# A change to a kernel

A Trainium2 kernel in Tile for eight cores. Each change is traced through the code before it is run; then its result is given, and at the end why.

## The inputs

From the reference program:

~~~python
kernel_name = 'mk_cond_seq_d2_seqx_r4_787b85'
~~~

The reference program's inputs, by name, type and shape, before any split over the cores:

~~~text
x: bfloat16 [2, 1024, 288]
cond_1152: bfloat16 [2, 288]
L0_cond_W_qkv: bfloat16 [288, 864]
L0_cond_b_qkv: bfloat16 [864]
L0_cond_W_proj: bfloat16 [288, 288]
L0_cond_b_proj: bfloat16 [288]
L0_cond_W_fc1: bfloat16 [288, 1152]
L0_cond_b_fc1: bfloat16 [1152]
L0_cond_W_fc2: bfloat16 [1152, 288]
L0_cond_b_fc2: bfloat16 [288]
L0_cond_W_ada: bfloat16 [288, 1728]
L0_cond_b_ada: bfloat16 [1728]
L1_cond_w_adaln: bfloat16 [288, 1728]
L1_cond_b_adaln: bfloat16 [1728]
L1_cond_w_qkv: bfloat16 [288, 864]
L1_cond_b_qkv: bfloat16 [864]
L1_cond_w_proj: bfloat16 [288, 288]
L1_cond_b_proj: bfloat16 [288]
L1_cond_w_gate: bfloat16 [288, 4]
L1_cond_w1: bfloat16 [4, 288, 1152]
L1_cond_b1: bfloat16 [4, 1152]
L1_cond_w2: bfloat16 [4, 1152, 288]
L1_cond_b2: bfloat16 [4, 288]
~~~

## The kernel

This version passes the check below.

~~~python
import concourse.bass as bass
import concourse.tile as tile
from concourse import mybir
from concourse.libnrt import PhysicalAddress, logical_to_physical_core_id
from concourse.masks import make_identity
F32 = mybir.dt.float32
F16 = mybir.dt.float16
BF16 = mybir.dt.bfloat16
ACTF = mybir.ActivationFunctionType
OP = mybir.AluOpType
AX = mybir.AxisListType
PSUM = bass.MemoryType.PSUM
SHIFT = 30.0
QS = 18 ** -0.5
KV_V = 512
KV_W = 512 + 304
GELU = ACTF.Gelu_apprx_tanh
LOOK = 2
def input_shard_spec():
    return {"x": ("core_a", ("core_b", "hbm"), None), "cond_1152": ("core_a", None)}
def chip_peers(arm):
    node = arm.node_id_4
    base = arm.logical % 128 - arm.logical % 8
    addr = [PhysicalAddress.from_phys(logical_to_physical_core_id(base + r, node, trn_type="TRN2"))
            for r in range(8)]
    return arm.logical % 8, addr
def kk(k):
    return 97 if k == 2 else 96
def kernel(tc, ins, outs):
    nc = tc.nc
    with tc.tile_pool(name="w", bufs=1) as W, tc.tile_pool(name="act", bufs=1) as A, \
            tc.tile_pool(name="tmp", bufs=3) as T, \
            tc.tile_pool(name="ps_s", bufs=2, space=PSUM) as PS, \
            tc.tile_pool(name="ps_o", bufs=1, space=PSUM) as PO, \
            tc.tile_pool(name="ps_m", bufs=2, space=PSUM) as PM:
        with tc.manual_schedule(engines={mybir.EngineType.PE, mybir.EngineType.Activation, mybir.EngineType.DVE,
                                        mybir.EngineType.Pool}):
            Kernel(tc, nc, ins, outs[0], W, A, T, PS, PO, PM).run()
class Kernel:
    def __init__(self, tc, nc, ins, out, W, A, T, PS, PO, PM):
        self.tc, self.nc, self.ins, self.out = tc, nc, ins, out
        self.W, self.A, self.T, self.PS, self.PO, self.PM = W, A, T, PS, PO, PM
        self.gate_dep = None
        self.last_gelu = None
    def mps(self, dt=F32, n=512):
        return self.PM.tile([128, n], dt, name="ps_m", tag="m")
    def order(self, later, earlier, sync=False):
        self.tc.add_manual_dep(
            later.ins, earlier.ins.name,
            mybir.DependencyInfo(mybir.DependencyClass.Sync if sync else mybir.DependencyClass.NoSync,
                                 mybir.DependencyReason.DATA), reason="order")
    def dma(self, eng, out, in_):
        d = eng.dma_start(out=out, in_=in_)
        if self.gate_dep is not None:
            self.order(d, self.gate_dep, sync=True)
        return d
    def load_aug(self, eng, name, w, b, n, tag=None):
        t = self.W.tile([97, 3, n], BF16, name=name, tag=tag or name)
        self.dma(eng, t[0:96, :, :], w.rearrange("(k p) n -> p k n", p=96))
        self.dma(eng, t[96:97, 2, :], b)
        return t
    def load_qkv(self, l, w, b, engs):
        self.dma(engs[0], self.qkv_w[l][0:96], w.rearrange("(k p) n -> p k n", p=96))
        self.dma(engs[1], self.qkv_w[l][96:97, 2, 576:864], b[None, 576:864])
        with self.nc.allow_non_contiguous_dma(reason="16 short runs per bias row"):
            for i in range(2):
                self.dma(engs[1], self.wqk[l][96:97, 2, i, :, :].rearrange("p q (h d) -> p (q h) d", d=32)[:, :, 0:18],
                         b[None, 288 * i:288 * (i + 1)].rearrange("o (h d) -> o h d", d=18))
    def clear_qk(self, l, eng):
        w = self.wqk[l]
        eng.memset(w[:], 0.0)
        for i, v in enumerate((-SHIFT / QS, 1.0)):
            eng.memset(w[96:97, 2, i, :, :].rearrange("p q (h d) -> p (q h) d", d=32)[:, :, 18:19], v)
    def pad_qk(self, l, engs):
        w, src = self.wqk[l], self.qkv_w[l]
        for n, (i, q) in enumerate((i, q) for i in range(2) for q in range(4)):
            engs[n % len(engs)].tensor_copy(
                w[0:96, :, i, q, :].rearrange("p k (h d) -> p k h d", d=32)[:, :, :, 0:18],
                src[0:96, :, i * 288 + q * 72:i * 288 + (q + 1) * 72].rearrange("p k (h d) -> p k h d", d=18))
    def act_set_exp(self):
        p = self.nc.scalar.preload_act_table_set("exp_and_others")
        if self.last_gelu is not None:
            self.order(p, self.last_gelu)
    def ln_stats(self, src):
        nc, T = self.nc, self.T
        st = T.tile([128, 6], F32, name="st", tag="st")
        mv = T.tile([128, 2], F32, name="mv", tag="mv")
        rs = T.tile([128, 1], F32, name="rs", tag="rs")
        nc.vector.bn_stats(st[:], src)
        nc.vector.bn_aggr(mv[:], st[:])
        nc.vector.tensor_scalar(rs[:], mv[:, 1:2], 1e-6, None, OP.add)
        nc.gpsimd.tensor_tensor(rs[:], rs[:], self.mhalf[:], OP.pow)
        return mv, rs
    def ln_apply(self, src, xh, mr):
        self.nc.vector.tensor_scalar(xh, src, mr[0][:, 0:1], mr[1][:], OP.subtract, OP.mult)
    def transposes(self, xh):
        ps = self.PM.tile([96, 3, 128], F16, name="ps_t", tag="m")
        for c in range(3):
            self.nc.tensor.transpose(ps[:, c, :], xh[:, c * 96:(c + 1) * 96], self.ident[:])
        return ps
    def modulate(self, ps, hT, ss, o, act_help):
        nc = self.nc
        for c in range(3):
            if act_help:
                nc.scalar.activation(hT[0:96, c, :], ps[:, c, :], ACTF.Identity,
                                     bias=ss[:, o + c:o + c + 1], scale=ss[:, o + 3 + c:o + 4 + c])
            else:
                nc.vector.tensor_scalar(hT[0:96, c, :], ps[:, c, :],
                                        ss[:, o + 3 + c:o + 4 + c], ss[:, o + c:o + c + 1], OP.mult, OP.add)
    def warm(self, n):
        ps = self.mps()
        for _ in range(n):
            self.nc.tensor.matmul(ps[:], lhsT=self.zero[:, 0:128], rhs=self.zero[:], start=True, stop=True)
    def new_hT(self, name):
        t = self.A.tile([97, 3, 128], F16, name=name)
        self.nc.vector.memset(t[96:97, 2, :], 1.0)
        return t
    def ada_cols(self, l, o):
        nc = self.nc
        w = self.ada_w[l]
        ss = self.ss[l]
        ps = self.mps()
        for jj in range(2):
            j = jj + o // 2
            for c in range(3):
                for k in range(3):
                    nc.tensor.matmul(ps[0:96, jj * 3 + c:jj * 3 + c + 1],
                                     lhsT=w[0:kk(k), k, j * 288 + c * 96:j * 288 + c * 96 + 96],
                                     rhs=self.sc[0:kk(k), k:k + 1], start=(k == 0), stop=(k == 2))
        nc.vector.tensor_copy(ss[:, o:o + 3], ps[0:96, 0:3])
        nc.vector.tensor_scalar(ss[:, o + 3:o + 6], ps[0:96, 3:6], 1.0, None, OP.add)
    def ada_gate(self, l, j):
        nc = self.nc
        ps = self.mps()
        for k in range(3):
            nc.tensor.matmul(ps[:, 0:288], lhsT=self.scb[0:kk(k), k, :],
                             rhs=self.ada_w[l][0:kk(k), k, j * 288:(j + 1) * 288], start=(k == 0), stop=(k == 2))
        gt = self.W.tile([128, 288], F32, name="g%d_%d" % (l, j), tag="g%d%d" % (l, j))
        nc.vector.tensor_copy(gt[:], ps[:, 0:288])
        return gt
    def k_proj(self, l, t, hT, eng=None):
        nc = self.nc
        ps = self.mps()
        for q in range(4):
            for k in range(3):
                nc.tensor.matmul(ps[:, q * 128:(q + 1) * 128], lhsT=self.wqk[l][0:kk(k), k, 1, q, :],
                                 rhs=hT[0:kk(k), k, :], start=(k == 0 and q == 0), stop=(k == 2),
                                 skip_group_check=True)
        if eng is nc.scalar:
            nc.scalar.copy(self.kv[l][t][0][:, 0:512], ps[:])
        else:
            nc.vector.tensor_copy(self.kv[l][t][0][:, 0:512], ps[:])
    def v_proj(self, l, t, hT):
        nc = self.nc
        ps = self.mps()
        for k in range(3):
            nc.tensor.matmul(ps[:, 0:288], lhsT=hT[0:kk(k), k, :], rhs=self.qkv_w[l][0:kk(k), k, 576:864],
                             start=(k == 0), stop=(k == 2))
        nc.vector.tensor_copy(self.kv[l][t][0][:, KV_V:].rearrange("p (h d) -> p h d", d=19)[:, :, 0:18],
                              ps[:, 0:288].rearrange("p (h d) -> p h d", d=18))
    def q_proj(self, l, t, hT, act_help):
        nc = self.nc
        for p in range(2):
            ps = self.mps()
            for i in range(2):
                for k in range(3):
                    nc.tensor.matmul(ps[:, i * 128:(i + 1) * 128], lhsT=self.wqk[l][0:kk(k), k, 0, 2 * p + i, :],
                                     rhs=hT[0:kk(k), k, :], start=(k == 0 and i == 0), stop=(k == 2),
                                     skip_group_check=True)
            for j in range(4):
                r = slice(32 * j, 32 * j + 32)
                dst, src = self.qm[t][r, j, 2 * p:2 * p + 2, :], ps[r, 0:256].rearrange("p (q n) -> p q n", n=128)
                if p == 1 and act_help:
                    nc.scalar.copy(dst, src)
                else:
                    nc.vector.tensor_copy(dst, src)
    def exchange(self, l, ts):
        tc = self.tc
        recv = [self.kv[l][t][j] for j in range(1, 4) for t in ts]
        with tc.collective(replica_groups=[list(range(8))], shared_outs=[t[:] for t in recv], sems=4) as cc:
            passed = cc.remote_sem_update_broadcast(cc.sems[3]).ins
            for arm in tc.SwitchCoreId([mybir.EngineType.Pool], n=512):
                r, addr = chip_peers(arm)
                for j in range(1, 4):
                    pa = addr[r - r % 4 + (r - j) % 4]
                    for t in ts:
                        cc.remote_dma(self.kv[l][t][j][:], self.kv[l][t][0][:], remote_sem=cc.sems[j - 1],
                                      pid=pa.pnc, routing_id=pa.rid, dma_engine_mask=0xffff)
            for j in range(1, 4):
                cc.wait_inc(cc.sems[j - 1], 16 * len(ts), acquire=[self.kv[l][t][j][:] for t in ts])
            cc.wait_inc(cc.sems[3], passed.remote_sem_inc(), acquire=[self.kv[l][ts[-1]][3][:]])
    def S(self, u):
        nc = self.nc
        l, qt, halves = self.units[u]
        sp = self.PS.tile([128, 2, 512], F32, name="s_ps", tag="s")
        for i, (q, (j, kt)) in enumerate(halves):
            nc.tensor.matmul(sp[:, i, :], lhsT=self.kv[l][kt][j][:, q * 128:(q + 1) * 128],
                             rhs=self.qm[qt][:, :, q, :], start=True, stop=True)
        pt = self.T.tile([128, 2, 512], BF16, name="pt", tag="pt", bufs=3)
        nc.scalar.activation(pt[:], sp[:], ACTF.Exp, scale=QS)
        self.pts[u] = pt
    def PV(self, u):
        nc = self.nc
        l, qt, halves = self.units[u]
        pt = self.pts.pop(u)
        n = self.seen.get((l, qt), 0)
        if n == 0:
            self.o_ps[l, qt] = self.PO.tile([128, 512], F32, name="o_ps%d" % qt, tag="o%d" % qt)
        o = self.o_ps[l, qt]
        last = None
        for i, (q, (j, kt)) in enumerate(halves):
            for jh in range(4):
                h = 4 * q + jh
                last = nc.tensor.matmul(
                    o[:, h * 19:(h + 1) * 19], lhsT=pt[:, i, jh * 128:(jh + 1) * 128],
                    rhs=self.kv[l][kt][j][:, KV_V + h * 19:KV_V + (h + 1) * 19],
                    start=(n == 0 and jh == 0 and i == 0), stop=(n == 15), skip_group_check=True)
        self.seen[l, qt] = n + 1
        return last
    def attn_out(self, l, t, xres, xo, wp):
        nc = self.nc
        ov = self.o_ps[l, t][:, 0:304].rearrange("p (h d) -> p h d", d=19)
        rec = self.T.tile([128, 16], F32, name="rec", tag="rec")
        osb = self.T.tile([128, 288], F16, name="osb", tag="osb", bufs=2)
        nc.vector.reciprocal(rec[:], ov[:, :, 18])
        nc.vector.tensor_tensor(osb[:].rearrange("p (h d) -> p h d", d=18), ov[:, :, 0:18],
                                rec[:, :, None].to_broadcast([128, 16, 18]), OP.mult)
        yield 1
        oT = self.oT[l][t]
        ps = self.PM.tile([72, 4, 128], F16, name="ps_t", tag="m")
        for c in range(4):
            nc.tensor.transpose(ps[:, c, :], osb[:, c * 72:(c + 1) * 72], self.ident[:])
        nc.vector.tensor_copy(oT[0:72, :, :], ps[:])
        yield 1
        ps = self.mps()
        for c in range(4):
            n = 73 if c == 3 else 72
            nc.tensor.matmul(ps[:, 0:288], lhsT=oT[0:n, c, :], rhs=wp()[0:n, c, :], start=(c == 0), stop=(c == 3))
        nc.vector.tensor_tensor(xo[:], ps[:, 0:288], xres, OP.add)
    def norm_T(self, src, hT, ss, o, fast, gap=3):
        xh = self.T.tile([128, 288], F16, name="xh", tag="xh")
        mr = self.ln_stats(src)
        self.ln_apply(src, xh[:], mr)
        yield 1 if fast else gap
        self.modulate(self.transposes(xh[:]), hT, ss, o, False)
        yield 1
    def fc1_group(self, ps, w1, chunks, hT):
        nc = self.nc
        for i, c in enumerate(chunks):
            for k in range(3):
                nc.tensor.matmul(ps[:, i * 128:(i + 1) * 128], lhsT=w1[0:kk(k), k, c * 128:(c + 1) * 128],
                                 rhs=hT[0:kk(k), k, :], start=(k == 0 and i % 4 == 0), stop=(k == 2),
                                 skip_group_check=True)
    def fc2(self, w2, b2, hm, ps):
        nc = self.nc
        nc.tensor.matmul(ps[:, 0:288], lhsT=self.ones[:], rhs=b2[:], start=True, stop=False)
        for c in range(9):
            nc.tensor.matmul(ps[:, 0:288], lhsT=hm[:, c, :], rhs=w2[:, c, :], start=False, stop=(c == 8))
    def chain0(self, t):
        nc, A, T = self.nc, self.A, self.T
        x2 = A.tile([128, 288], F32, name="x2_%d" % t)
        yield from self.attn_out(0, t, self.xt[:, t, :], x2, lambda: self.G["wp0"])
        h2T = self.new_hT("h2T0_%d" % t)
        yield from self.norm_T(x2[:], h2T, self.ss[0], 6, t == 1)
        hm = T.tile([128, 36, 128], F16, name="hmall", tag="hmall", bufs=2)[:, 0:9, :]
        if t == 0:
            for g in range(3):
                ps = self.mps()
                self.fc1_group(ps, self.fc1, range(3 * g, 3 * g + 3), h2T)
                nc.vector.tensor_copy(hm[:, 3 * g:3 * g + 3, :], ps[:, 0:384].rearrange("p (c n) -> p c n", n=128))
                yield 1
            self.last_gelu = nc.scalar.activation(hm[:], hm[:], GELU)
        else:
            for g in range(3):
                ps = self.mps()
                self.fc1_group(ps, self.fc1, range(3 * g, 3 * g + 3), h2T)
                self.last_gelu = nc.scalar.activation(hm[:, 3 * g:3 * g + 3, :],
                                                      ps[:, 0:384].rearrange("p (c n) -> p c n", n=128), GELU)
        self.act_set_exp()
        yield 1
        ps = self.mps()
        self.fc2(self.w2g, self.b2g, hm, ps)
        x3 = A.tile([128, 288], F32, name="x3_%d" % t)
        nc.vector.tensor_tensor(x3[:], ps[:, 0:288], x2[:], OP.add)
        self.x3[t] = x3
        hT = self.new_hT("hT1_%d" % t)
        yield from self.norm_T(x3[:], hT, self.ss[1], 0, True)
        self.k_proj(1, t, hT, nc.scalar if t == 1 else nc.vector)
        yield 1
        self.v_proj(1, t, hT)
        self.exchange(1, [t])
        yield 1
        self.q_proj(1, t, hT, True)
        yield 1
    def gating(self, hT):
        nc, T = self.nc, self.T
        lg = T.tile([128, 4], F32, name="lg", tag="lg")
        ps = self.mps()
        for k in range(3):
            nc.tensor.matmul(ps[:, 0:4], lhsT=hT[0:96, k, :], rhs=self.L1["gate"][:, k, :],
                             start=(k == 0), stop=(k == 2))
        nc.vector.tensor_copy(lg[:], ps[:, 0:4])
        cnt = T.tile([128, 4], F32, name="cnt", tag="cnt")
        cmp = T.tile([128, 4, 4], F32, name="cmp", tag="cmp")
        for j in range(4):
            lj = lg[:, j:j + 1]
            if j > 0:
                nc.vector.tensor_tensor(cmp[:, j, 0:j], lj.to_broadcast([128, j]), lg[:, 0:j], OP.is_gt)
            nc.vector.tensor_tensor(cmp[:, j, j:4], lj.to_broadcast([128, 4 - j]), lg[:, j:4], OP.is_ge)
        nc.vector.tensor_reduce(cnt[:], cmp[:].rearrange("p j e -> p e j"), AX.X, OP.add)
        sel = T.tile([128, 4], F32, name="sel", tag="sel")
        nc.vector.tensor_scalar(sel[:], cnt[:], 2.5, None, OP.is_lt)
        sl = T.tile([128, 4], F32, name="sl", tag="sl")
        nc.vector.tensor_tensor(sl[:], sel[:], lg[:], OP.mult)
        sm = T.tile([128, 1], F32, name="sm", tag="sm")
        nc.vector.tensor_reduce(sm[:], sl[:], AX.X, OP.add)
        d = T.tile([128, 4], F32, name="d", tag="d")
        nc.vector.tensor_scalar(d[:], lg[:], 2.0, sm[:], OP.mult, OP.subtract)
        nc.scalar.activation(d[:], d[:], ACTF.Tanh, scale=0.5)
        nc.vector.tensor_scalar(d[:], d[:], 0.5, 0.5, OP.mult, OP.add)
        cw = T.tile([128, 4], F32, name="cw", tag="cw")
        nc.vector.tensor_tensor(cw[:], d[:], sel[:], OP.mult)
        return cw
    def chain1(self, t, tail):
        nc, A, T, L1 = self.nc, self.A, self.T, self.L1
        x4 = A.tile([128, 288], F32, name="x4_%d" % t)
        yield from self.attn_out(1, t, self.x3[t][:], x4, lambda: self.G["wp1"])
        h2T = self.new_hT("h2T1_%d" % t)
        yield from self.norm_T(x4[:], h2T, self.ss[1], 6, tail)
        hm = T.tile([128, 36, 128], F16, name="hmall", tag="hmall", bufs=2)
        acc = A.tile([128, 288], F32, name="acc%d" % t)
        def out_expert(e):
            ps = self.mps()
            self.fc2(L1["w2"][e], L1["b2"][e], hm[:, 9 * e:9 * e + 9, :], ps)
            if e == 0:
                nc.vector.tensor_scalar(acc[:], ps[:, 0:288], cw[:, 0:1], None, OP.mult)
            else:
                nc.vector.scalar_tensor_tensor(acc[:], ps[:, 0:288], cw[:, e:e + 1], acc[:], OP.mult, OP.add)
        def group(ps, c0, c1):
            for i, c in enumerate(range(c0, c1)):
                for k in range(3):
                    nc.tensor.matmul(ps[:, i * 128:(i + 1) * 128],
                                     lhsT=L1["w1"][c // 9][0:kk(k), k, (c % 9) * 128:(c % 9 + 1) * 128],
                                     rhs=h2T[0:kk(k), k, :], start=(k == 0 and i % 4 == 0), stop=(k == 2),
                                     skip_group_check=True)
        def gelu(c0, c1, src):
            self.last_gelu = nc.scalar.activation(hm[:, c0:c1, :], src, GELU)
        cw = self.gating(h2T)
        yield 1
        c = 0
        while c < 36 and not self.attn_done:
            ps = self.mps()
            group(ps, c, c + 4)
            nc.vector.tensor_copy(hm[:, c:c + 4, :], ps[:].rearrange("p (c n) -> p c n", n=128))
            c += 4
            yield 2
        done = 0
        if c:
            gelu(0, c, hm[:, 0:c, :])
        while done < 4:
            if c < 36:
                n = min(8, 36 - c)
                ps = self.PS.tile([128, 1024], F32, name="s_ps", tag="s")
                group(ps, c, c + n)
                gelu(c, c + n, ps[:, 0:128 * n].rearrange("p (c n) -> p c n", n=128))
                c += n
                yield 1
            if 9 * (done + 1) <= c - 8 or c == 36:
                out_expert(done)
                done += 1
                yield 1
        fin = A.tile([128, 288], BF16, name="fin%d" % t)
        nc.vector.tensor_tensor(acc[:], acc[:], self.G["g1"][:], OP.mult)
        nc.vector.tensor_tensor(fin[:], acc[:], x4[:], OP.add)
        fall = A.tile([128, 8, 288], BF16, name="fall%d" % t)
        with self.tc.collective(replica_groups=[list(range(8))], shared_outs=[fall[:]], sems=1) as cc:
            inc = cc.remote_dma_broadcast_einops(fall[:], fin[:], remote_sem=cc.sems[0], repeat="R p f -> S p R f")
            cc.wait_inc(cc.sems[0], inc, acquire=[fall[:]])
        of = self.out.rearrange("b (r t p) c -> p (b r) t c", t=2, p=128)
        nc.sync.dma_start(out=of[:, :, t, :], in_=fall[:])
        yield 1
    def b2_rows(self, name):
        t = self.W.tile([128, 288], BF16, name=name)
        self.nc.gpsimd.memset(t[:], 0.0)
        return t
    def run(self):
        tc, nc, ins, W, A, T = self.tc, self.nc, self.ins, self.W, self.A, self.T
        p0, p1 = "L0_cond_", "L1_cond_"
        c_col = W.tile([96, 3], BF16, name="c_col")
        xt = self.xt = A.tile([128, 2, 288], BF16, name="xt")
        ada0 = W.tile([97, 3, 1728], BF16, name="ada0", tag="ada")
        self.ada_w = [ada0]
        self.qkv_w = [W.tile([97, 3, 864], BF16, name="qkv%d" % l) for l in range(2)]
        self.wqk = [W.tile([97, 3, 2, 4, 128], BF16, name="wqk%d" % l) for l in range(2)]
        self.ss = [W.tile([96, 12], F32, name="ss%d" % l) for l in range(2)]
        self.zero = W.tile([128, 512], F16, name="zero")
        self.mhalf = W.tile([128, 1], F32, name="mhalf")
        self.sc = W.tile([97, 3], F16, name="sc")
        self.qm = [A.tile([128, 4, 4, 128], F16, name="qm%d" % t) for t in range(2)]
        self.ident = W.tile([128, 128], F16, name="ident")
        wa = ins[p0 + "W_ada"].rearrange("(k p) n -> p k n", p=96)
        nc.sync.dma_start(out=xt[:], in_=ins["x"][0].rearrange("(t p) c -> p t c", p=128))
        with nc.allow_non_contiguous_dma(reason="tiny"):
            nc.scalar.dma_start(out=c_col[:], in_=ins["cond_1152"][0].rearrange("(k p) -> p k", p=96))
        nc.sync.dma_start(out=ada0[0:96, :, 0:576], in_=wa[:, :, 0:576])
        nc.scalar.dma_start(out=ada0[96:97, 2, :], in_=ins[p0 + "b_ada"][None, :])
        self.act_set_exp()
        nc.vector.memset(self.zero[:], 0.0)
        nc.vector.memset(self.mhalf[:], -0.5)
        nc.vector.memset(self.sc[:], 1.0)
        make_identity(nc, self.ident[:])
        hT = [self.new_hT("hT0_%d" % t) for t in range(2)]
        self.clear_qk(0, nc.vector)
        self.load_qkv(0, ins[p0 + "W_qkv"], ins[p0 + "b_qkv"], [nc.sync, nc.sync])
        nc.sync.dma_start(out=ada0[0:96, :, 576:1728], in_=wa[:, :, 576:1728])
        self.warm(9)
        nc.gpsimd.memset(self.qm[0][:], 0.0)
        xh = [T.tile([128, 288], F16, name="xh", tag="xh") for t in range(2)]
        ex = W.tile([96, 3], F32, name="ex")
        nc.scalar.activation(ex[:], c_col[:], ACTF.Exp, scale=-1.0)
        mr0 = self.ln_stats(xt[:, 0, :])
        nc.vector.tensor_scalar(ex[:], ex[:], 1.0, None, OP.add)
        nc.vector.reciprocal(ex[:], ex[:])
        nc.vector.tensor_tensor(self.sc[0:96, :], ex[:], c_col[:], OP.mult)
        mr1 = self.ln_stats(xt[:, 1, :])
        self.ln_apply(xt[:, 0, :], xh[0][:], mr0)
        self.ln_apply(xt[:, 1, :], xh[1][:], mr1)
        nc.gpsimd.memset(self.qm[1][:], 0.0)
        self.pad_qk(0, [nc.vector])
        self.ada_cols(0, 0)
        pt0 = [self.transposes(xh[t][:]) for t in range(2)]
        for t in range(2):
            self.modulate(pt0[t], hT[t], self.ss[0], 0, t == 1)
        self.scb = W.tile([97, 3, 128], F16, name="scb")
        nc.gpsimd.tensor_copy(self.scb[:], self.sc[:, :, None].to_broadcast([97, 3, 128]))
        self.kv = [[[A.tile([128, KV_W], F16, name="kv%d_%d_%d" % (l, t, j)) for j in range(4)]
                    for t in range(2)] for l in range(2)]
        for l in range(2):
            for t in range(2):
                nc.gpsimd.memset(self.kv[l][t][0][:, KV_V:], 1.0)
        self.oT = [[A.tile([73, 4, 128], F16, name="oT%d_%d" % (l, t)) for t in range(2)] for l in range(2)]
        self.ones = W.tile([128, 128], F16, name="ones")
        def load_proj(eng, l, w, b):
            t = W.tile([73, 4, 288], BF16, name="proj%d" % l)
            nc.gpsimd.memset(t[:], 0.0)
            self.dma(eng, t[0:72], w.rearrange("(k p) n -> p k n", p=72))
            self.dma(eng, t[72:73, 3, :], b)
            return t
        proj = [load_proj(nc.sync, 0, ins[p0 + "W_proj"], ins[p0 + "b_proj"][None, :])]
        self.fc1 = self.load_aug(nc.sync, "fc1", ins[p0 + "W_fc1"], ins[p0 + "b_fc1"][None, :], 1152)
        fc2 = W.tile([128, 9, 288], BF16, name="fc2")
        self.dma(nc.sync, fc2[:], ins[p0 + "W_fc2"].rearrange("(k p) n -> p k n", p=128))
        b2_0 = self.b2_rows("b2_0")
        self.dma(nc.sync, b2_0[0:1, :], ins[p0 + "b_fc2"][None, :])
        L1 = self.L1 = {}
        G = self.G = {}
        self.x3 = [None, None]
        self.w2g = W.tile([128, 9, 288], F16, name="w2g")
        self.b2g = W.tile([128, 288], F16, name="b2g")
        def fold_gate(l, g):
            wp = W.tile([73, 4, 288], F16, name="wp%d" % l)
            for c in range(4):
                nc.gpsimd.tensor_tensor(wp[:, c, :], proj[l][:, c, :], g[0:73, :], OP.mult)
            return wp
        def hook_load(last):
            self.gate_dep = last
            w = W.tile([97, 3, 1728], BF16, name="ada1", tag="ada")
            self.dma(nc.sync, w[0:96], ins[p1 + "w_adaln"].rearrange("(k p) n -> p k n", p=96))
            self.dma(nc.sync, w[96:97, 2, :], ins[p1 + "b_adaln"][None, :])
            self.ada_w.append(w)
            self.clear_qk(1, nc.gpsimd)
            self.load_qkv(1, ins[p1 + "w_qkv"], ins[p1 + "b_qkv"], [nc.sync, nc.sync])
            proj.append(load_proj(nc.sync, 1, ins[p1 + "w_proj"], ins[p1 + "b_proj"][None, :]))
            L1["gate"] = W.tile([96, 3, 4], BF16, name="wgate")
            self.dma(nc.sync, L1["gate"][:], ins[p1 + "w_gate"].rearrange("(k p) n -> p k n", p=96))
            L1["w1"], L1["w2"], L1["b2"] = [], [], []
            for e in range(4):
                L1["w1"].append(self.load_aug(nc.sync, "w1_%d" % e, ins[p1 + "w1"][e], ins[p1 + "b1"][e:e + 1], 1152))
                t = W.tile([128, 9, 288], BF16, name="w2_%d" % e)
                self.dma(nc.sync, t[:], ins[p1 + "w2"][e].rearrange("(k p) n -> p k n", p=128))
                L1["w2"].append(t)
                b2 = self.b2_rows("b2_1_%d" % e)
                self.dma(nc.sync, b2[0:1, :], ins[p1 + "b2"][e:e + 1])
                L1["b2"].append(b2)
        def gate_msa0(last):
            G["wp0"] = fold_gate(0, self.ada_gate(0, 2))
        def gate_mlp0(last):
            g = self.ada_gate(0, 5)
            nc.gpsimd.tensor_tensor(self.b2g[:], b2_0[:], g[:], OP.mult)
            for c in range(9):
                nc.gpsimd.tensor_tensor(self.w2g[:, c, :], fc2[:, c, :], g[:], OP.mult)
        def pad1(last):
            self.pad_qk(1, [nc.gpsimd])
        def gate_msa1(last):
            G["wp1"] = fold_gate(1, self.ada_gate(1, 2))
        def gate_mlp1(last):
            G["g1"] = self.ada_gate(1, 5)
        U = self.units = []
        quads = range(4)
        def both(l, qt, k0, k1):
            return [(l, qt, [(q, k0), (q, k1)]) for q in quads]
        def single(l, qt, k):
            return [(l, qt, [(q, k), (q + 1, k)]) for q in (0, 2)]
        U += both(0, 0, (0, 0), (0, 1)) + both(0, 1, (0, 0), (0, 1))
        for qt in range(2):
            for j in range(1, 4):
                U += both(0, qt, (j, 0), (j, 1))
        U += single(1, 0, (0, 0)) + single(1, 0, (1, 0)) + both(1, 0, (2, 0), (3, 0))
        U += single(1, 1, (0, 0)) + single(1, 1, (1, 0))
        U += single(1, 0, (0, 1)) + single(1, 0, (1, 1)) + both(1, 0, (2, 1), (3, 1))
        U += both(1, 1, (2, 0), (3, 0)) + both(1, 1, (0, 1), (1, 1)) + both(1, 1, (2, 1), (3, 1))
        self.pts, self.seen, self.o_ps = {}, {}, {}
        self.attn_done = False
        N = len(U)
        hooks = {1: lambda last: self.ada_cols(0, 6), 2: gate_msa0, 3: gate_mlp0, 4: hook_load, 14: pad1,
                 15: lambda last: self.ada_cols(1, 0), 17: lambda last: self.ada_cols(1, 6), 33: gate_msa1,
                 41: gate_mlp1}
        c00, c01 = self.chain0(0), self.chain0(1)
        c10, c11 = self.chain1(0, False), self.chain1(1, True)
        plan = [[c00, 19, 1], [c01, 31, 2], [c10, 51, 1]]
        need = {32: (c00, c01), 40: (c01, None)}
        self.k_proj(0, 0, hT[0])
        self.q_proj(0, 0, hT[0], True)
        self.k_proj(0, 1, hT[1], nc.scalar)
        self.S(0)
        self.S(1)
        self.v_proj(0, 0, hT[0])
        self.v_proj(0, 1, hT[1])
        self.exchange(0, [0, 1])
        self.q_proj(0, 1, hT[1], False)
        for l in range(2):
            for t in range(2):
                nc.gpsimd.memset(self.oT[l][t][:], 1.0)
        nc.gpsimd.memset(self.ones[:], 1.0)
        ahead = 2
        for u in range(N):
            while ahead < min(N, u + 3) and ahead not in need:
                self.S(ahead)
                ahead += 1
            last = self.PV(u)
            if u in hooks:
                hooks[u](last)
            for st in plan:
                if u >= st[1]:
                    for _ in range(st[2]):
                        st[1] = u
                        d = next(st[0], None)
                        if d is None:
                            st[1] = N
                            break
                        if d > 1:
                            st[1] = u + d
                            break
            if u + 1 in need:
                first, second = need.pop(u + 1)
                while next(first, None) is not None:
                    more = next(first, None)
                    if second is not None:
                        next(second, None)
                    if more is None:
                        break
                while ahead < min(N, u + 3) and ahead not in need:
                    self.S(ahead)
                    ahead += 1
        self.attn_done = True
        rest = [c11, c10]
        while rest:
            d = next(rest[0], None)
            if d is None:
                rest.pop(0)
            elif len(rest) > 1:
                for _ in range(d):
                    if next(rest[1], None) is None:
                        rest.pop(1)
                        break
~~~

## The check

Each version is built for the chip and then run in the instruction-level simulator with its race detector on. The run must end, and the outputs must be finite and agree with the reference within bounds. A version can fail by a data race, a semaphore race, a deadlock, NaN or inf, wrong values, a read of memory that it has not written, or a refusal by the build. The simulator fills memory that was never written with NaN and refuses most reads of bytes that still belong to an earlier tile. Tile gives a tile its slot at its first write; tiles of one tag take their slots in the order in which the code first writes them, while other ready work may be reordered; a deadlock over slots is found when the kernel is built.

## Change 1, to the kernel above

~~~diff
--- before.py
+++ after.py
@@ -11,6 +11,7 @@
 AX = mybir.AxisListType
 PSUM = bass.MemoryType.PSUM
 SHIFT = 30.0
+DEN_MIN, DEN_MAX = 1e-28, 1e30
 QS = 18 ** -0.5
 KV_V = 512
 KV_W = 512 + 304
@@ -217,28 +218,89 @@
                     start=(n == 0 and jh == 0 and i == 0), stop=(n == 15), skip_group_check=True)
         self.seen[l, qt] = n + 1
         return last
+    def range_check(self, l, t):
+        nc, T = self.nc, self.T
+        den = self.o_ps[l, t][:, 0:304].rearrange("p (h d) -> p h d", d=19)[:, :, 18]
+        low = T.tile([128, 16], F32, name="low", tag="low", bufs=2)
+        good = T.tile([128, 16], F32, name="good", tag="good", bufs=2)
+        cnt = T.tile([128, 1], F16, name="cntg", tag="cntg", bufs=2)
+        nc.vector.tensor_scalar(low[:], den, DEN_MIN, None, OP.is_ge)
+        nc.vector.scalar_tensor_tensor(good[:], den, DEN_MAX, low[:], OP.is_le, OP.mult)
+        with nc.allow_low_precision(reason="a count of at most 16 is exact in fp16"):
+            nc.vector.tensor_reduce(cnt[:], good[:], AX.X, OP.add)
+        return cnt
+    def range_flag(self, cnt):
+        nc = self.nc
+        ps = self.mps()
+        nc.tensor.matmul(ps[:, 0:1], lhsT=self.ones[:], rhs=cnt[:], start=True, stop=True)
+        flag = self.T.tile([1, 1], mybir.dt.int32, name="flag", tag="flag", bufs=2)
+        nc.vector.tensor_scalar(flag[:], ps[0:1, 0:1], 2047.5, None, OP.is_lt)
+        E = mybir.EngineType
+        return nc.values_load(flag[:], engines=[E.PE, E.Activation, E.DVE], min_val=0, max_val=1)
+    def true_max_attention(self, l, t):
+        nc, T = self.nc, self.T
+        o = self.o_ps[l, t]
+        first = True
+        for h in range(16):
+            q, jh = h // 4, h % 4
+            sp = self.PS.tile([128, 8, 128], F32, name="s_ps", tag="s")
+            for i in range(8):
+                nc.tensor.matmul(sp[:, i, :], lhsT=self.qm[t][:, jh, q, :],
+                                 rhs=self.kv[l][i % 2][i // 2][:, q * 128:(q + 1) * 128],
+                                 start=(i % 4 == 0), stop=True, skip_group_check=True)
+            mx = T.tile([128, 1], F32, name="mx", tag="mx", bufs=2)
+            nc.vector.tensor_reduce(mx[:], sp[:], AX.XY, OP.max)
+            nc.vector.tensor_scalar(mx[:], mx[:], -QS, None, OP.mult)
+            p = T.tile([128, 2, 512], BF16, name="pt", tag="pt", bufs=3)
+            nc.scalar.activation(p[:].rearrange("p a n -> p (a n)"), sp[:].rearrange("p i n -> p (i n)"), ACTF.Exp,
+                                 bias=mx[:], scale=QS)
+            pT = self.PM.tile([128, 1024], BF16, name="ps_t", tag="m")
+            pf = p[:].rearrange("p a n -> p (a n)")
+            for i in range(8):
+                nc.tensor.transpose(pT[:, i * 128:(i + 1) * 128], pf[:, i * 128:(i + 1) * 128], self.ident_b[:])
+            ptt = T.tile([128, 2, 512], BF16, name="pt", tag="pt", bufs=3)
+            pf2 = ptt[:].rearrange("p a n -> p (a n)")
+            nc.vector.tensor_copy(pf2, pT[:])
+            for i in range(8):
+                nc.tensor.matmul(o[:, h * 19:(h + 1) * 19], lhsT=pf2[:, i * 128:(i + 1) * 128],
+                                 rhs=self.kv[l][i % 2][i // 2][:, KV_V + h * 19:KV_V + (h + 1) * 19],
+                                 start=first, stop=(i == 7), skip_group_check=True)
+                first = False
     def attn_out(self, l, t, xres, xo, wp):
         nc = self.nc
-        ov = self.o_ps[l, t][:, 0:304].rearrange("p (h d) -> p h d", d=19)
+        osb = self.T.tile([128, 288], F16, name="osb", tag="osb", bufs=2)
         rec = self.T.tile([128, 16], F32, name="rec", tag="rec")
-        osb = self.T.tile([128, 288], F16, name="osb", tag="osb", bufs=2)
-        nc.vector.reciprocal(rec[:], ov[:, :, 18])
-        nc.vector.tensor_tensor(osb[:].rearrange("p (h d) -> p h d", d=18), ov[:, :, 0:18],
-                                rec[:, :, None].to_broadcast([128, 16, 18]), OP.mult)
-        yield 1
         oT = self.oT[l][t]
-        ps = self.PM.tile([72, 4, 128], F16, name="ps_t", tag="m")
-        for c in range(4):
-            nc.tensor.transpose(ps[:, c, :], osb[:, c * 72:(c + 1) * 72], self.ident[:])
-        nc.vector.tensor_copy(oT[0:72, :, :], ps[:])
-        yield 1
-        ps = self.mps()
-        for c in range(4):
-            n = 73 if c == 3 else 72
-            nc.tensor.matmul(ps[:, 0:288], lhsT=oT[0:n, c, :], rhs=wp()[0:n, c, :], start=(c == 0), stop=(c == 3))
-        nc.vector.tensor_tensor(xo[:], ps[:, 0:288], xres, OP.add)
+        def normalize():
+            ov = self.o_ps[l, t][:, 0:304].rearrange("p (h d) -> p h d", d=19)
+            nc.vector.reciprocal(rec[:], ov[:, :, 18])
+            nc.vector.tensor_tensor(osb[:].rearrange("p (h d) -> p h d", d=18), ov[:, :, 0:18],
+                                    rec[:, :, None].to_broadcast([128, 16, 18]), OP.mult)
+        def o_transpose():
+            ps = self.PM.tile([72, 4, 128], F16, name="ps_t", tag="m")
+            for c in range(4):
+                nc.tensor.transpose(ps[:, c, :], osb[:, c * 72:(c + 1) * 72], self.ident[:])
+            nc.vector.tensor_copy(oT[0:72, :, :], ps[:])
+        def project():
+            ps = self.mps()
+            for c in range(4):
+                n = 73 if c == 3 else 72
+                nc.tensor.matmul(ps[:, 0:288], lhsT=oT[0:n, c, :], rhs=wp()[0:n, c, :], start=(c == 0), stop=(c == 3))
+            nc.vector.tensor_tensor(xo[:], ps[:, 0:288], xres, OP.add)
+        normalize()
+        cnt = self.range_check(l, t)
+        yield 1
+        o_transpose()
+        flag = self.range_flag(cnt)
+        yield 1
+        project()
+        with self.tc.If(flag > 0):
+            self.true_max_attention(l, t)
+            normalize()
+            o_transpose()
+            project()
     def norm_T(self, src, hT, ss, o, fast, gap=3):
-        xh = self.T.tile([128, 288], F16, name="xh", tag="xh")
+        xh = self.T.tile([128, 288], F16, name="xh", tag="xh", bufs=2)
         mr = self.ln_stats(src)
         self.ln_apply(src, xh[:], mr)
         yield 1 if fast else gap
@@ -411,11 +473,12 @@
         make_identity(nc, self.ident[:])
         hT = [self.new_hT("hT0_%d" % t) for t in range(2)]
         self.clear_qk(0, nc.vector)
+        self.ident_b = W.tile([128, 128], BF16, name="ident_b")
         self.load_qkv(0, ins[p0 + "W_qkv"], ins[p0 + "b_qkv"], [nc.sync, nc.sync])
         nc.sync.dma_start(out=ada0[0:96, :, 576:1728], in_=wa[:, :, 576:1728])
         self.warm(9)
         nc.gpsimd.memset(self.qm[0][:], 0.0)
-        xh = [T.tile([128, 288], F16, name="xh", tag="xh") for t in range(2)]
+        xh = [T.tile([128, 288], F16, name="xh", tag="xh", bufs=2) for t in range(2)]
         ex = W.tile([96, 3], F32, name="ex")
         nc.scalar.activation(ex[:], c_col[:], ACTF.Exp, scale=-1.0)
         mr0 = self.ln_stats(xt[:, 0, :])
@@ -532,6 +595,7 @@
             for t in range(2):
                 nc.gpsimd.memset(self.oT[l][t][:], 1.0)
         nc.gpsimd.memset(self.ones[:], 1.0)
+        nc.gpsimd.tensor_copy(self.ident_b[:], self.ident[:])
         ahead = 2
         for u in range(N):
             while ahead < min(N, u + 3) and ahead not in need:
~~~

### Trace

1. The diff in order.
   - `DEN_MIN, DEN_MAX`: two host constants.
   - `range_check`: reads `o_ps[l, t]` (PSUM tag `o0` or `o1`) and writes `low`, `good` and `cntg`, two slots each.
   - `range_flag`: a one-column matmul into a tag `m` bank, an int32 tile `flag`, and `values_load` on PE, Activation and DVE.
   - `true_max_attention`: uses tags `s`, `m`, `pt` and `mx`, and rewrites the `o` bank.
   - `attn_out`: the old body becomes three closures, with a conditional block after `project()`.
   - `xh` drops from 3 slots to 2 at both sites.
   - `ident_b`: new W tile, written by a Pool copy before the main loop.

2. Flag arithmetic. `low` is 1.0 where den >= 1e-28, and `good` is (den <= 1e30) * low. `cnt` is at most 16, exact in fp16. The ones matmul sums 128 partitions: 128*16 = 2048 in fp32. Then `2047.5, None, OP.is_lt` gives 0 when all are good and 1 when one is missing, since 2047 < 2047.5. The shift row puts -30 into each exponent, so with moderate scores the denominator is about 1024*e^-30, near 1e-10. That lies inside the range, so the likely path is flag 0, provided the drawn scores are moderate.

3. Operand rules in the check. `scalar_tensor_tensor(good[:], den, DEN_MAX, low[:], ...)` has one PSUM and one SBUF tensor input. The Trainium skill on PSUM allows VectorE at most one PSUM tensor input, so this is legal. The fp16 reduction sits under `allow_low_precision`. `flag` is written to SBUF from partition 0, and its source is partition 0 of an `m` bank. `ones` is written by `nc.gpsimd.memset(self.ones[:], 1.0)` before the loop; the first flag comes at u >= 20. All operands have a writer.

4. PSUM space. `s` is 2 tiles of 2 banks, `o0` and `o1` take 1 each, and `m` is 2 of 1: eight banks. `sp` as [128, 8, 128] fp32 is 4096 bytes, the old `s` size. `pT` as [128, 1024] bf16 is 2048 bytes, exactly one bank. No tag grows.

5. SBUF is tight, so it is added per partition with 32-byte rounding.
   - W before: ada 10368, qkv 10368, wqk 12288, proj 4608, fc1 6912, fc2 5184, w2g 5184, wp 4608, gates 4608, w1 27648, w2 20736, five b2 rows 2880, b2g 576, zero 1024, scb 768, ident 256, ones 256, ss 128, and five small ones (c_col, mhalf, sc, ex, wgate) 160. The sum is 118560.
   - A: xt 1152, qm 8192, kv 26112, oT 4096, x2/x3/x4 6912, eight hT 6144, acc 2304, fin 1152, fall 9216. The sum is 65280.
   - T before: pt 6144, hmall 18432, xh 1728, osb 1152, rec 192, cmp 192, and ten small triples 960. The sum is 28800.
   - Total before: 212640, against about 212,800.
   - Added: ident_b 256, low 128, good 128, cntg 64, flag 64, mx 64, which is 704. Removed: 576 from `xh`.
   - New total: 212768, leaving a few tens of bytes. It fits, unless the conditional needs hidden SBUF, which no printed line shows.

6. Does `xh` with two slots stall? At the start, `xh[0]` and `xh[1]` fill both, and `transposes` reads both before any chain. Each chain holds one `xh`, from `ln_apply` to its transposes. c00 and c01 may overlap, giving two. c01 is exhausted by the need at 40 and c10 starts at 51, so c10 and c11 are the other pair. Two slots suffice.

7. Does tag `pt` deadlock in the conditional? After PV(19), `ahead` is 22, so the pt of units 20 and 21 are live. The same shape holds at most later trips: two outstanding, one free. `p` takes the third slot. `ptt` is a fourth tile, but its first write is `tensor_copy(pf2, pT[:])`, which needs all eight transposes, and those are the last reads of `p`. Slots are granted at first write from free ones, so `ptt` takes the slot of `p`. Head 1's `p` follows head 0's eight PV matmuls in PE order. Head 15 repeats it. No slot waits on PV(u+1), which stands later.

8. Tags `s` and `m`. The outstanding `s` tiles are freed by Exp instructions already issued before the block; head h's `sp` is freed by its own Exp. Every `m` tile is consumed before its step yields: `range_flag` ends with the DVE read, `o_transpose` and `project` with a DVE read. So at the block no `m` tile waits on later code.

9. Lifetimes of `o`. The block still writes `o_ps[0, t]`, so bank `o0` must stay until c00 passes it. Units: 8 + 24 = 32 for layer 0, then qt 0 of layer 1 from 32 and qt 1 from 40. `need` at 32 exhausts c00 and at 40 exhausts c01, and the S calls stop at those numbers too. So the new `o` tiles and the `q_proj(1, t)` overwrite of `qm[t]` come after the block that reads them. For layer 1 the qt 0 units end at 51, where c10 starts. `osb` and `rec` now live until the block; each chain pair needs at most two, with 2 and 3 slots.

10. The taken branch, for build legality and meaning. `sp[:, i, :]` is query by key, with K=128 and N=128; `start=(i % 4 == 0)` is once per bank. `qm` is zero off its head's block, so the head is isolated. Transposes are bf16 in, bf16 out and bf16 identity, matching. The first PV matmul has start and the rest do not: it clears the bank's bits, so each other head's first write overwrites and later ones accumulate. The block issues on PE, Activation and DVE alone, matching the engines of `values_load`. `ident_b` is written after `make_identity`.

11. Ordering through the condition. `flag` and its register loads are ordinary tile accesses, and semaphores are generated by Tile. The last writer of `xo` is either `project()`, both on DVE before `ln_stats`. The flag value lives across one yield; c01's flag and c00's are separate values. The order edges of `act_set_exp` link instructions outside any block. In the tail c10's Gelu can precede c11's block with its Exp; the skill says a compiler pass puts a table load before an activation that needs one. How the conditional merges semaphore counts of an untaken side under `manual_schedule` is not printed.

12. Could branching differ across cores and hang a collective? The exchanges and the broadcast stand outside the block, so every core issues them once in the same order whatever its flag. No cycle forms.

13. Weighing: no certain fault appears. What remains is the margin of a few tens of bytes and the unseen handling of a conditional in a manually ordered kernel. The riskiest new access is `ptt` in a three-slot tag with two units outstanding; `nc.vector.tensor_copy(pf2, pT[:])`, following the last read of `p`, closes it. The forecast is a pass, with a build refusal or deadlock next.

Verdict before the run: it passes the check (chance of passing: 73 in 100).

### Result

The version deadlocked.

~~~text
concourse.bass_interp.DeadlockException: Deadlock detected!
Tile pt_3938 (needed by I-3925, BassTileConditionalBlock from kernel.py::297) is waiting for a slot of tag 'pt' (without tag= or offset=, a tile's tag is its name) of pool 'tmp' (bufs=3); only 2 of that tag's slots are held (by pt_3874, pt_3909), but this control-flow block can't start until as many are free as its body uses.
If the tiles on a line above must be live at the same time, raise bufs= for their tag or give some of them another tag.
Core 0, ins I-4469, InstMemset from kernel.py::117 deadlocked waiting for instruction I-3925, BassTileConditionalBlock from kernel.py::297 to start in instruction I-4469
Core 0, ins I-4474, InstBNStats from kernel.py::90 deadlocked waiting for instruction I-4467, InstTensorTensor from kernel.py::289 to complete in instruction I-4474
Core 0, ins I-4474, InstBNStats from kernel.py::90 deadlocked waiting for instruction I-4469, InstMemset from kernel.py::117 to start in instruction I-4474
Core 0, ins I-4475, InstBNStatsAggregate from kernel.py::91 deadlocked waiting for instruction I-4474, InstBNStats from kernel.py::90 to complete in instruction I-4475
Core 0, ins I-4476, InstTensorScalarPtr from kernel.py::92 deadlocked waiting for instruction I-4475, InstBNStatsAggregate from kernel.py::91 to complete in instruction I-4476
Core 0, ins I-4477, InstTensorTensor from kernel.py::93 deadlocked waiting for instruction I-4476, InstTensorScalarPtr from kernel.py::92 to complete in instruction I-4477
Core 0, ins I-4478, InstTensorScalarPtr from kernel.py::96 deadlocked waiting for instruction I-4477, InstTensorTensor from kernel.py::93 to complete in instruction I-4478
Core 0, ins I-4478, InstTensorScalarPtr from kernel.py::96 deadlocked waiting for instruction I-4467, InstTensorTensor from kernel.py::289 to complete in instruction I-4478
[cut]
~~~

## Trying a fix

The message stops `BassTileConditionalBlock` I-3925 at line 297, the `with self.tc.If(flag > 0):` of the first chain: `pt_3938` is a `pt` tile of its body. The block can't start until as many `pt` slots are free as its body uses. `p` and `ptt` of `true_max_attention` use at least two of three. `pt_3874` and `pt_3909` are likely the tiles of the two S calls ahead; their PV calls stand behind the block, so one slot stays free. The change set this off by tagging `p` and `ptt` as `pt`. Step 7 of the trace granted slots inside the block. A fourth or fifth `pt` slot costs 2048 bytes each, more than is left. One `hmall` slot, 9216 bytes, holds both halves, and another chain holds at most one. The layer 1 block at trip 51 is mended too.

~~~diff
--- before.py
+++ after.py
@@ -242,4 +242,6 @@
         o = self.o_ps[l, t]
         first = True
+        pp = T.tile([128, 2, 1024], BF16, name="hmall", tag="hmall", bufs=2)
+        pf, pf2 = pp[:, 0, :], pp[:, 1, :]
         for h in range(16):
             q, jh = h // 4, h % 4
@@ -252,13 +254,9 @@
             nc.vector.tensor_reduce(mx[:], sp[:], AX.XY, OP.max)
             nc.vector.tensor_scalar(mx[:], mx[:], -QS, None, OP.mult)
-            p = T.tile([128, 2, 512], BF16, name="pt", tag="pt", bufs=3)
-            nc.scalar.activation(p[:].rearrange("p a n -> p (a n)"), sp[:].rearrange("p i n -> p (i n)"), ACTF.Exp,
+            nc.scalar.activation(pf, sp[:].rearrange("p i n -> p (i n)"), ACTF.Exp,
                                  bias=mx[:], scale=QS)
             pT = self.PM.tile([128, 1024], BF16, name="ps_t", tag="m")
-            pf = p[:].rearrange("p a n -> p (a n)")
             for i in range(8):
                 nc.tensor.transpose(pT[:, i * 128:(i + 1) * 128], pf[:, i * 128:(i + 1) * 128], self.ident_b[:])
-            ptt = T.tile([128, 2, 512], BF16, name="pt", tag="pt", bufs=3)
-            pf2 = ptt[:].rearrange("p a n -> p (a n)")
             nc.vector.tensor_copy(pf2, pT[:])
             for i in range(8):
~~~

The body no longer names `pt`; it needs one `hmall` slot, and at each of the four blocks at most one is held, by a chain whose `fc2` does not wait for this block. The space total is unchanged, since 4096 bytes fit the 9216-byte slot. Tags `s`, `m` and `mx` have their last uses before the block. The main risk is a later fault in the conditional, hidden so far by the deadlock; it weighs moderately. Chance of passing: 77 in 100.

The patched version passed the check.

The pass confirms that freeing the block from tag `pt` removes the deadlock; the patched version was not run on a chip, and no result shows whether the taken branch ran. The patch cures the fault. It gives up rotating buffers between heads. Holding back the S calls before a block is another place. "The layer 1 block at trip 51" is false: `c10` starts at 51, and two yields put its block at 53. "By a chain whose `fc2` does not wait for this block" is false at the fourth block: `c10` holds an `hmall` slot there, and its last `fc2` calls are written after the block of `c11`, behind it in the manual order of PE. This does no harm, since the body needs one slot of two and the other is free.

## Why change 1 failed

The rule that decides is the message's: a control-flow block starts only when as many slots of each tag are free as its body uses, slots that its own tiles already hold aside. Before the change `attn_out` held no conditional and took no `pt` slot. Only `S` wrote `pt` tiles, and the loop bound `u + 3` kept at most three live in the three slots, each released by a `PV` that waited for no block that needs a `pt` slot.

On a chip. The build stops while the instructions are being ordered, so no program exists and nothing reaches a chip.

The trace in hindsight. Step 7 went wrong. It counted two outstanding `pt` tiles rightly, then let `ptt` take "the slot of `p`", as if the block's tiles were granted one by one at first write like straight-line code. Its close, that no slot waits on PV(u+1), is false: the block waits for at least one slot that only a `PV` call written after it releases. It also counted after PV(19), where the chain starts; two yields put the block after PV(21), where `ahead` is 24 and units 22 and 23 are outstanding, the same count.

Step 8 had the same gap: it checked that outside `s` and `m` tiles are released, not how many slots the body asks for together. There the gap did no harm: the patched version keeps the per-head tiles of `s`, `m` and `mx` and passes.

Step 13 named `ptt` as the riskiest access and closed it with `nc.vector.tensor_copy(pf2, pT[:])`, which orders data inside the body and frees nothing before entry.

To carry over. When a control-flow block is added, count for each tag the slots its body uses against those free at entry, slots that its own tiles already hold aside. Where too few are free, check that the missing ones are released by instructions that do not wait for the block. A holder released only after the block does no harm while enough other slots are free.
